# A change to a kernel

A Trainium2 kernel in raw Bass. Each change is traced through the code before it is run; then its result is given, and at the end why.

## The inputs

From the reference program:

~~~python
kernel_name = 'mk_gnn_resnorm_d2_gnn_r8_156d92'
~~~

The reference program's inputs, by name, type and shape:

~~~text
x: float32 [6250, 128]
src: int32 [106250]
dst: int32 [106250]
L0_gnn_W_in: float32 [128, 256]
L0_gnn_b_in: float32 [256]
L0_gnn_router_W: float32 [3, 512, 8]
L0_gnn_router_b: float32 [3, 8]
L0_gnn_weak_W: float32 [3, 4, 256, 256]
L0_gnn_weak_b: float32 [3, 4, 256]
L0_gnn_strong_W1: float32 [3, 4, 256, 512]
L0_gnn_strong_b1: float32 [3, 4, 512]
L0_gnn_strong_W2: float32 [3, 4, 512, 256]
L0_gnn_strong_b2: float32 [3, 4, 256]
L0_gnn_conf_W: float32 [3, 256, 1]
L0_gnn_conf_b: float32 [3, 1]
L0_gnn_W_out: float32 [256, 128]
L0_gnn_b_out: float32 [128]
L1_gnn_W1: float32 [128, 128]
L1_gnn_a_src1: float32 [4, 32]
L1_gnn_a_dst1: float32 [4, 32]
L1_gnn_b1: float32 [128]
L1_gnn_W2: float32 [128, 128]
L1_gnn_a_src2: float32 [1, 128]
L1_gnn_a_dst2: float32 [1, 128]
L1_gnn_b2: float32 [128]
~~~

## The kernel

This version passes the check below. Parts that the changes do not touch are left out, as marked.

~~~python
import concourse.bass as bass
from concourse import mybir
from contextlib import ExitStack
F32 = mybir.dt.float32
BF16 = mybir.dt.bfloat16
I32 = mybir.dt.int32
U32 = mybir.dt.uint32
ALU = mybir.AluOpType
ACT = mybir.ActivationFunctionType
AX = mybir.AxisListType
P = 128
N = 6250
E = 106250
GROUPS = -(-N // P)
NP = GROUPS * P
ET = 832
EP = ET * P
DUMMY = NP
IN, H, LAYERS = 128, 256, 3
LOOPS = 3750
NW, NS = 4, 4
NE = NW + NS
HEADS, HID = 4, 32
HC = HID + 1
GW = HEADS * HC + HEADS
SLOTS = 4
RING = 32
UNITS = RING // SLOTS
RUN = 64
COLS = GROUPS * RUN + RUN
UMAX = (E + GROUPS * 2 * SLOTS + RING) // SLOTS
CAP = UMAX * SLOTS + RUN
STRIDE = 22
HIST = 8
LOWEST = -1.5e38
DUMMY_SCORE = -1.0e38
EPS_LN = 1e-5
EPS_GAT = 1e-16
def w(eng, sem, value):
    if not (isinstance(value, int) and value <= 0):
        eng.wait_ge(sem, value)
def gnn_kernel(nc, x, src, dst, W_in, b_in, router_W, router_b, weak_W, weak_b, strong_W1, strong_b1,
               strong_W2, strong_b2, conf_W, conf_b, W_out, b_out, W1, a_src1, a_dst1, b1, W2, a_src2,
               a_dst2, b2, out):
    ctx = ExitStack()
    with ctx:
        def sb(name, shape, dt=F32):
            return ctx.enter_context(nc.sbuf_tensor(name, shape, dt))
        def sem(name):
            return ctx.enter_context(nc.semaphore(name))
        def dram(name, shape, dt=F32):
            return nc.dram_tensor(name, shape, dt, kind="Internal").ap()
# ... lines 53 to 56 left out
        PART_ROWS = (0, 32, 64)
        h_res = sb("h_res", [P, GROUPS, H])
        x_res = sb("x_res", [P, GROUPS, IN])
# ... lines 60 to 68 left out
        run_raw = wbuf[:, 0:GROUPS * RUN].bitcast(I32).rearrange("p (g k) -> p g k", k=RUN)
        slots_sb = wbuf[:, GROUPS * RUN:GROUPS * RUN + COLS].bitcast(I32)
# ... lines 71 to 109 left out
        cum_at = sb("cum_at", [1, GROUPS + 2], I32)
# ... lines 111 to 135 left out
        part = sb("part", [P, H])
        strong = [sb(f"strong{i}", [P, NS, 4, P]) for i in range(2)]
        weak = sb("weak", [P, NW, H])
        room = [t[:].rearrange("p s c n -> p (s c n)") for t in strong]
# ... lines 140 to 145 left out
        logit = sb("logit", [P, NE + 1])
        top = sb("top", [P, 8])
        top_at = sb("top_at", [P, 8], U32)
        top_f = sb("top_f", [P, 2])
        ex_in = sb("ex_in", [P, 2])
        ex = sb("ex", [P, 2])
        gate_n = sb("gate_n", [P, 4])
        gate_ab = sb("gate_ab", [P, 2, NE])
        gates = sb("gates", [P, NE])
        gates_t = [sb(f"gates_t{i}", [NE, P]) for i in range(2)]
        x1 = [sb(f"x1_{i}", [P, IN]) for i in range(2)]
        x1_t = [sb(f"x1_t{i}", [P, IN]) for i in range(2)]
        ln_st = sb("ln_st", [P, 6])
        ln_of = sb("ln_of", [P, 2])
        ln_mv = sb("ln_mv", [P, GROUPS, 2])
        ln_r = sb("ln_r", [P, 3, GROUPS])
        ad_cur = sb("ad_cur", [P, HEADS])
        score = sb("score", [P, SLOTS + 1, HEADS])
        m_new = sb("m_new", [P, HEADS])
        shifted = sb("shifted", [P, SLOTS + 1, HEADS])
        gacc = sb("gacc", [P, HEADS, HC])
        rden = sb("rden", [P, HEADS])
        def bank(name):
            return ctx.enter_context(nc.psum_tensor(name, [P, 512], F32))
        ps_w1 = [bank("ps_w1a"), bank("ps_w1b")]
        ps_weak = [bank("ps_weak_a"), bank("ps_weak_b")]
        ps_gate = bank("ps_gate")
        ps_moe = bank("ps_moe")
        ps_tr = bank("ps_tr")
        ps_sum = bank("ps_sum")
        acc = ps_sum[:, 0:H]
        s_const, s_ints, s_par, s_xin, s_dummy, s_wts = (sem(n) for n in (
            "s_const", "s_ints", "s_par", "s_xin", "s_dummy", "s_wts"))
        s_keys, s_1h, s_1h_used, s_hist, s_tot, s_pre, s_off, s_offT = (sem(n) for n in (
            "s_keys", "s_1h", "s_1h_used", "s_hist", "s_tot", "s_pre", "s_off", "s_offT"))
        s_bkt, s_bsum, s_bscan, s_below, s_base, s_own, s_rank, s_meta, s_scat, s_perm = (sem(n) for n in (
            "s_bkt", "s_bsum", "s_bscan", "s_below", "s_base", "s_own", "s_rank", "s_meta", "s_scat", "s_perm"))
        s_runs, s_hperm, s_xperm, s_degp, s_degT, s_kmax, s_cumP, s_cum, s_slots, s_slotst, s_long, s_longrun, s_longst = (sem(n) for n in (
            "s_runs", "s_hperm", "s_xperm", "s_degp", "s_degT", "s_kmax", "s_cumP", "s_cum", "s_slots",
            "s_slotst", "s_long", "s_longrun", "s_longst"))
        s_xc, s_xT, s_xTs, s_h0, s_h0s, s_h0st, s_prep, s_prepP = (sem(n) for n in (
            "s_xc", "s_xT", "s_xTs", "s_h0", "s_h0s", "s_h0st", "s_prep", "s_prepP"))
        gathered = [sem(f"gathered{u}") for u in range(UNITS)]
        staged = [sem(f"staged{h}") for h in range(2)]
        half_begun, arrived, round_gathered, ring_free, table_done = (sem(n) for n in (
            "half_begun", "arrived", "round_gathered", "ring_free", "table_done"))
        hcur_ready, agg_ready, opT_ready, opT_copied = sem("hcur_ready"), sem("agg_ready"), sem("opT_ready"), sem("opT_copied")
        logits_ready, logits_copied, top_ready, exp_ready, gates_ready = (sem(n) for n in (
            "logits_ready", "logits_copied", "top_ready", "exp_ready", "gates_ready"))
        w1_ready, relu_ready, gated, w2_ready = sem("w1_ready"), sem("relu_ready"), sem("gated"), sem("w2_ready")
        weak_ready, weak_copied, weak_added = sem("weak_ready"), sem("weak_copied"), sem("weak_added")
        bcast_ready, gatesT_ready, gatesT_copied, h_done = sem("bcast_ready"), sem("gatesT_ready"), sem("gatesT_copied"), sem("h_done")
        hout_ready, houtT_ready, houtT_copied, b_out_ready, z_ready, var_ready, rstd_ready = (sem(n) for n in (
            "hout_ready", "houtT_ready", "houtT_copied", "b_out_ready", "z_ready", "var_ready", "rstd_ready"))
        x1_ready, x1T_ready, x1T_copied, ones_set, row_ready, row_done = (sem(n) for n in (
            "x1_ready", "x1T_ready", "x1T_copied", "ones_set", "row_ready", "row_done"))
        shift_ready, p_ready, neg_ready, nexp_ready, z_done = (sem(n) for n in (
            "shift_ready", "p_ready", "neg_ready", "nexp_ready", "z_done"))
        s_out = sem("s_out")
        block = ctx.enter_context(nc.Block())
        n_par = [0]
        def units_of(eng, g):
            return (eng.value_load(cum[0:1, bass.ds(g, 1)], min_val=0, max_val=UMAX),
                    eng.value_load(cum[0:1, bass.ds(g + 1, 1)], min_val=2, max_val=UMAX))
        def all_units(eng):
            return eng.value_load(cum[0:1, GROUPS:GROUPS + 1], min_val=UNITS, max_val=UMAX)
        WT_DMAS = 2 * 2 + 4 + 1
        PAR_DMAS = 5 + 3 + 4 * LAYERS + 2 * (2 + 2 * HEADS)
        @block.sync
        def _(sp):
            sp.dma_start(dst_i[:], dst.rearrange("(p t) -> p t", p=P)).then_inc(s_ints, 16)
            sp.dma_start(x_res[:], x.rearrange("(g p) n -> p g n", p=P)).then_inc(s_xin, 16)
            sp.wait_ge(s_prep, 1)
            def par(o, i):
                sp.dma_start(o, i).then_inc(s_par, 16)
                n_par[0] += 1
# ... lines 222 to 255 left out
            sp.dma_start(perm[:], meta_tab.rearrange("(p g) c -> p g c", p=P)).then_inc(s_perm, 16)
            sp.wait_ge(s_slots, 1)
            sp.dma_start(slot_tab[:, 0:COLS], slots_sb).then_inc(s_slotst, 16)
            sp.wait_ge(s_long, 1)
            total = all_units(sp)
            bodies = total // UNITS
# ... lines 262 to 286 left out
        def _(pool):
# ... lines 288 to 328 left out
            for g in range(GROUPS):
                pool.indirect_dma_start(out=run_raw[:, g, :], out_offset=None, in_=src.rearrange("(a e) -> a e", a=1),
                                        in_offset=bass.IndirectOffsetOnAxis(ap=perm[:, g, 1:2], axis=1))\
                    .then_inc(gathered[UNITS - 1] if g < SLOTS else s_runs, 16)
            pool.wait_ge(s_h0st, 16 * GROUPS)
            for g in range(GROUPS):
                pool.indirect_dma_start(out=h_res[:, g, :], out_offset=None, in_=hidden_tab[0],
                                        in_offset=bass.IndirectOffsetOnAxis(ap=perm[:, g, 0:1], axis=0)).then_inc(s_hperm, 16)
            pool.wait_ge(s_slotst, 16)
            pool.wait_ge(s_cum, 1)
            most = pool.value_load(cum[0:1, GROUPS + 1:GROUPS + 2], min_val=1, max_val=E)
            with pool.If(most > RUN // SLOTS):
                with pool.Fori(0, GROUPS) as g:
# ... lines 342 to 345 left out
                    with pool.Fori(c0, c1) as c:
# ... lines 347 to 351 left out
                        pool.indirect_dma_start(out=long_raw[:], out_offset=None, in_=src.rearrange("(a e) -> a e", a=1),
                                                in_offset=bass.IndirectOffsetOnAxis(ap=long_idx[:, 0:1], axis=1)).then_inc(s_longrun, 16)
                        pool.wait_ge(s_longrun, c * 16 + 16)
                        nc.gpsimd.tensor_tensor(long_raw[:], long_raw[:], long_dummy[:], ALU.subtract)
                        pool.drain()
# ... lines 357 to 362 left out
                        pool.drain()
                        pool.dma_start(slot_tab[:, bass.ds(c * SLOTS, SLOTS)], long_raw[:]).then_inc(s_longst, 16)
                        nc.gpsimd.tensor_scalar(long_off[:, 0:1], long_off[:, 0:1], float(SLOTS), None, ALU.add)
                        nc.gpsimd.tensor_scalar(long_off[:, 1:2], long_off[:, 1:2], float(-SLOTS), None, ALU.add)
                        pool.wait_ge(s_longst, c * 16 + 16)
            pool.drain().then_inc(s_long, 1)
            pool.wait_ge(s_dummy, 16 * (LAYERS + 4))
            total = all_units(pool)
            bodies = total // UNITS
            for r in range(LAYERS + 2):
# ... lines 373 to 389 left out
                if r == LAYERS - 1:
                    for g in range(GROUPS):
                        pool.indirect_dma_start(out=x_res[:, g, :], out_offset=None, in_=x,
                                                in_offset=bass.IndirectOffsetOnAxis(ap=perm[:, g, 0:1], axis=0)).then_inc(s_xperm, 16)
                for g in range(GROUPS):
                    ids = bass.IndirectOffsetOnAxis(ap=perm[:, g, 0:1], axis=0)
                    if r < LAYERS - 1:
                        pool.wait_ge(h_done, r * GROUPS + g + 1)
                        pool.indirect_dma_start(out=hidden_tab[r + 1], out_offset=ids, in_=h_res[:, g, :], in_offset=None)\
                            .then_inc(table_done, 16)
# ... lines 400 to 410 left out
        def _(dve):
# ... lines 412 to 490 left out
            nc.vector.tensor_copy(deg_p[:], perm[:, :, 2])
            dve.drain().then_inc(s_degp, 1)
            nc.vector.tensor_copy(loop_cap[:], perm[:, :, 0])
            dve.drain()
# ... lines 495 to 499 left out
            nc.vector.reciprocal(rdeg[:], rdeg[:])
            dve.wait_ge(s_degT, 1)
            nc.vector.tensor_reduce(kmax[:], ps_tr[0:GROUPS, 256:384], AX.X, ALU.max)
            dve.drain()
# ... lines 504 to 507 left out
            nc.vector.tensor_copy(kmax[:], kmax_i[:])
            dve.drain().then_inc(s_kmax, 1)
            dve.wait_ge(s_cumP, 1)
            nc.vector.tensor_copy(cum_f[:, 0:GROUPS + 1], ps_sum[0:1, 128:128 + GROUPS + 1])
            nc.vector.tensor_reduce(cum_f[:, GROUPS + 1:GROUPS + 2], ps_sum[0:1, 256:256 + GROUPS], AX.X, ALU.max)
            dve.drain()
            nc.vector.tensor_copy(cum[:], cum_f[:])
            nc.vector.tensor_scalar(cum_at[:], cum_f[:], float(SLOTS), float(COLS - RUN), ALU.mult, ALU.min)
            dve.drain()
            nc.vector.tensor_scalar(cum[:, GROUPS:GROUPS + 1], cum_f[:, GROUPS:GROUPS + 1], float(UNITS - 1), None, ALU.add)
            dve.drain()
            nc.vector.tensor_scalar(cum[:, GROUPS:GROUPS + 1], cum[:, GROUPS:GROUPS + 1], UNITS.bit_length() - 1,
                                    UNITS.bit_length() - 1, ALU.logical_shift_right, ALU.logical_shift_left)
            dve.drain().then_inc(s_cum, 1)
            dve.wait_ge(s_h0s, GROUPS)
            nc.vector.tensor_tensor(run_m.rearrange("p (g k) -> p g k", k=RUN), iota[:, 0:RUN].unsqueeze(1).to_broadcast([P, GROUPS, RUN]),
                                    deg_p[:].unsqueeze(2).to_broadcast([P, GROUPS, RUN]), ALU.is_lt)
            dve.wait_ge(gathered[UNITS - 1], 16 * SLOTS)
            dve.wait_ge(s_runs, 16 * (GROUPS - SLOTS))
            nc.vector.tensor_scalar(run_f, run_raw.rearrange("p g k -> p (g k)"), float(-DUMMY), None, ALU.add)
            dve.drain()
            nc.vector.tensor_tensor(run_f, run_f, run_m, ALU.mult)
            dve.drain()
            nc.vector.tensor_scalar(run_raw.rearrange("p g k -> p (g k)"), run_f, float(DUMMY), None, ALU.add)
            with dve.Fori(0, GROUPS) as g:
                at = dve.value_load(cum_at[0:1, bass.ds(g, 1)], min_val=0, max_val=COLS - RUN)
                dve.drain()
                nc.vector.tensor_copy(slots_sb[:, bass.ds(at, RUN)], run_raw[:, bass.ds(g, 1), :].rearrange("p a k -> p (a k)"))
            dve.drain().then_inc(s_slots, 1)
            total = all_units(dve)
            def aggregate(r, g):
                n = g + r * GROUPS
                c0, c1 = units_of(dve, g)
                dve.drain()
                nc.vector.memset(acc, 0.0)
                with dve.Fori(total * r + c0, total * r + c1) as q:
                    dve.drain()
                    dve.wait_ge(arrived, q + (r + 2))
                    nc.vector.tensor_reduce(part[:], ring[:, bass.ds((q % UNITS) * SLOTS, SLOTS), :].rearrange("p s n -> p n s"),
                                            AX.X, ALU.add).then_inc(ring_free, 1)
                    dve.drain()
                    nc.vector.tensor_tensor(acc, acc, part[:], ALU.add)
                dve.drain()
                w(dve, opT_ready, n)
                nc.vector.tensor_scalar(agg[:], acc, rdeg[:, bass.ds(g, 1)], None, ALU.mult).then_inc(agg_ready, 1)
            def gate_experts(r, g, odd):
                n = g + r * GROUPS
                dve.wait_ge(bcast_ready, n + 1)
                for s in range(NS):
                    dve.wait_ge(relu_ready, n * NS + (s + 1))
                    nc.vector.tensor_tensor(strong[odd][:, s, :, :], strong[odd][:, s, :, :],
                                            ps_gate[:, s * P:(s + 1) * P].unsqueeze(1).to_broadcast([P, 4, P]), ALU.mult).then_inc(gated, 1)
                dve.wait_ge(weak_copied, n + 1)
                nc.vector.tensor_reduce(part[:], weak[:].rearrange("p e n -> p n e"), AX.X, ALU.add).then_inc(weak_added, 1)
                dve.drain()
                hg = h_res[:, bass.ds(g, 1), :].rearrange("p a n -> p (a n)")
                nc.vector.tensor_tensor(hg, hg, part[:], ALU.add)
            def add_strong(r, g):
                dve.drain()
                dve.wait_ge(w2_ready, g + (r * GROUPS + 1))
                hg = h_res[:, bass.ds(g, 1), :].rearrange("p a n -> p (a n)")
                nc.vector.tensor_tensor(hg, hg, ps_moe[:, 0:H], ALU.add).then_inc(h_done, 1)
            def choose(r, g):
                n = g + r * GROUPS
                dve.wait_ge(logits_copied, n + 1)
                nc.vector.tensor_scalar(ex_in[:, 1:2], logit[:, NE:NE + 1], -1.0, None, ALU.mult)
                nc.vector.max(top[:], logit[:, 0:NE])
                dve.drain()
                nc.vector.max_index(top_at[:], top[:], logit[:, 0:NE])
                nc.vector.tensor_tensor(ex_in[:, 0:1], top[:, 1:2], top[:, 0:1], ALU.subtract)
                dve.drain().then_inc(top_ready, 1)
                nc.vector.tensor_copy(top_f[:], top_at[:, 0:2])
                dve.drain()
                dve.wait_ge(exp_ready, n + 1)
                nc.vector.tensor_scalar(gate_n[:, 0:2], ex[:], 1.0, None, ALU.add)
                dve.drain()
                nc.vector.reciprocal(gate_n[:, 0:2], gate_n[:, 0:2])
                dve.drain()
                nc.vector.tensor_tensor(gate_n[:, 2:3], gate_n[:, 0:1], gate_n[:, 1:2], ALU.mult)
                dve.drain()
                nc.vector.tensor_tensor(gate_n[:, 3:4], gate_n[:, 2:3], ex[:, 0:1], ALU.mult)
                dve.drain()
                for k in range(2):
                    nc.vector.tensor_scalar(gate_ab[:, k, :], iota[:, 0:NE], top_f[:, k:k + 1], gate_n[:, 2 + k:3 + k], ALU.is_equal, ALU.mult)
                dve.drain()
                nc.vector.tensor_tensor(gates[:], gate_ab[:, 0, :], gate_ab[:, 1, :], ALU.add).then_inc(gates_ready, 1)
            dve.wait_ge(s_hperm, 16 * GROUPS)
            for r in range(LAYERS):
                def step(g, odd):
                    aggregate(r, g)
                    add_strong(r, g - 3)
                    gate_experts(r, g - 2, odd)
                    choose(r, g - 1)
                aggregate(r, 0)
                aggregate(r, 1)
                choose(r, 0)
                aggregate(r, 2)
                gate_experts(r, 0, 0)
                choose(r, 1)
                with dve.Fori(0, (GROUPS - 3) // 2) as i:
                    step(i * 2 + 3, 1)
                    step(i * 2 + 4, 0)
                add_strong(r, GROUPS - 3)
                gate_experts(r, GROUPS - 2, 1)
                choose(r, GROUPS - 1)
                gate_experts(r, GROUPS - 1, 0)
                add_strong(r, GROUPS - 2)
                add_strong(r, GROUPS - 1)
            def moments(g):
                dve.drain()
                nc.vector.bn_stats(ln_st[:], x_res[:, bass.ds(g, 1), :].rearrange("p a n -> p (a n)"))
                dve.drain()
                nc.vector.bn_aggr(ln_of[:], ln_st[:])
                dve.drain()
                nc.vector.tensor_copy(ln_mv[:, bass.ds(g, 1), :].rearrange("p a n -> p (a n)"), ln_of[:])
            def all_rstd(count):
                dve.drain()
                nc.vector.tensor_scalar(ln_r[:, 0, :], ln_mv[:, :, 1], EPS_LN, None, ALU.add).then_inc(var_ready, 1)
                dve.wait_ge(rstd_ready, count)
            nc.vector.memset(gat_rows, 1.0).then_inc(ones_set, 1)
            dve.wait_ge(s_xperm, 16 * GROUPS)
            def residual(g, odd):
                xg = x_res[:, bass.ds(g, 1), :].rearrange("p a n -> p (a n)")
                dve.wait_ge(b_out_ready, g + 1)
                nc.vector.tensor_tensor(xg, ps_weak[odd][:, 0:IN], xg, ALU.add).then_inc(z_ready, 1)
                moments(g)
            with dve.Fori(0, GROUPS // 2) as i:
                residual(i * 2, 0)
                residual(i * 2 + 1, 1)
            residual(GROUPS - 1, 0)
            all_rstd(1)
            def normalize(g, odd):
                xg = x_res[:, bass.ds(g, 1), :].rearrange("p a n -> p (a n)")
                return nc.vector.tensor_scalar(xg, xg, ln_mv[:, bass.ds(g, 1), 0:1].rearrange("p a n -> p (a n)"),
                                               ln_r[:, 2, bass.ds(g, 1)], ALU.subtract, ALU.mult)
            def x1_row(g, odd, before):
                if before:
                    dve.wait_ge(x1T_ready, g - 1)
                normalize(g, odd)
                dve.drain()
                nc.vector.tensor_copy(x1[odd][:], x_res[:, bass.ds(g, 1), :].rearrange("p a n -> p (a n)")).then_inc(x1_ready, 1)
            x1_row(0, 0, False)
            x1_row(1, 1, False)
            with dve.Fori(1, GROUPS // 2) as i:
                x1_row(i * 2, 0, True)
                x1_row(i * 2 + 1, 1, True)
            x1_row(GROUPS - 1, 0, True)
            for k in range(2):
                r = LAYERS + k
                def rows_of(unit):
                    return ring[:, bass.ds(unit % UNITS * SLOTS, SLOTS), 0:GW]
                def score_unit(q):
                    dve.wait_ge(arrived, total * LAYERS + q + (r + 2))
                    nc.vector.tensor_tensor(score[:, 0:SLOTS, :], rows_of(q)[:, :, GW - HEADS:GW],
                                            ad_cur[:].unsqueeze(1).to_broadcast([P, SLOTS, HEADS]), ALU.add)
                def leaky():
                    nc.vector.scalar_tensor_tensor(score[:, 0:SLOTS, :], score[:, 0:SLOTS, :], 0.2, score[:, 0:SLOTS, :], ALU.mult, ALU.max)
                def highest():
                    nc.vector.tensor_reduce(m_new[:], score[:].rearrange("p s h -> p h s"), AX.X, ALU.max)
                def shift():
                    nc.vector.tensor_tensor(shifted[:], score[:], m_new[:].unsqueeze(1).to_broadcast([P, SLOTS + 1, HEADS]), ALU.subtract)
                    dve.drain().then_inc(shift_ready, 1)
                    nc.vector.tensor_copy(score[:, SLOTS, :], m_new[:])
                def weigh(count, unit):
                    p = ps_gate[:, 0:(SLOTS + 1) * HEADS].rearrange("p (s h) -> p s h", h=HEADS)
                    dve.wait_ge(p_ready, count)
                    nc.vector.tensor_tensor(terms[:, SLOTS, :, :], gacc[:], p[:, SLOTS, :].unsqueeze(2).to_broadcast([P, HEADS, HC]), ALU.mult)
                    nc.vector.tensor_tensor(terms[:, 0:SLOTS, :, :], rows_of(unit)[:, :, 0:HEADS * HC].rearrange("p s (h c) -> p s h c", c=HC),
                                            p[:, 0:SLOTS, :].unsqueeze(3).to_broadcast([P, SLOTS, HEADS, HC]), ALU.mult).then_inc(ring_free, 1)
                def add_up():
                    nc.vector.tensor_reduce(gacc[:].rearrange("p h c -> p (h c)"), terms[:].rearrange("p s h c -> p (h c) s"), AX.X, ALU.add)
# ... lines 679 to 745 left out
            all_rstd(2)
            with dve.Fori(0, GROUPS) as g:
                normalize(g, 0).then_inc(z_done, 1)
        @block.scalar
        def _(act):
            act.wait_ge(s_prepP, 1)
            nc.scalar.activation(b1_t[:], ps_weak[0][:, 0:LAYERS * NS * 4], ACT.Copy)
            act.drain().then_inc(s_prepP, 1)
            for k in range(2):
                act.wait_ge(s_prepP, 3 + 4 * k)
                nc.scalar.activation(gat_wt[:], ps_weak[0][:, 128:256], ACT.Copy)
                act.drain().then_inc(s_prepP, 1)
                act.wait_ge(s_prepP, 5 + 4 * k)
                nc.scalar.activation(gat_w[k][:, P:P + 2 * HEADS], ps_weak[1][:, 0:2 * HEADS], ACT.Copy)
                act.drain().then_inc(s_prepP, 1)
            act.wait_ge(s_xin, 16)
            with act.Fori(0, GROUPS) as g:
                nc.scalar.activation(x1[0][:], x_res[:, bass.ds(g, 1), :].rearrange("p a n -> p (a n)"), ACT.Copy).then_inc(s_xc, 1)
                act.wait_ge(s_xT, g + 1)
                nc.scalar.activation(x1_t[0][:], ps_w1[0][:, 0:P], ACT.Copy).then_inc(s_xTs, 1)
                act.wait_ge(s_h0, g + 1)
                nc.scalar.activation(h_res[:, bass.ds(g, 1), :].rearrange("p a n -> p (a n)"), ps_w1[1][:, 0:H], ACT.Copy).then_inc(s_h0s, 1)
            def operands(r, g, odd):
                n = g + r * GROUPS
                if r == 0:
                    act.wait_ge(s_hperm, 16 * GROUPS)
                else:
                    act.wait_ge(h_done, g + ((r - 1) * GROUPS + 1))
                w(act, opT_ready, n)
                nc.scalar.activation(h_cur[0][:], h_res[:, bass.ds(g, 1), :].rearrange("p a n -> p (a n)"), ACT.Copy).then_inc(hcur_ready, 1)
                act.wait_ge(opT_ready, n + 1)
                w(act, logits_ready, n)
                nc.scalar.activation(h_t[0][:], ps_tr[:, 0:H], ACT.Copy)
                w(act, weak_ready, n - 1)
                nc.scalar.activation(agg_t[odd][:], ps_tr[:, H:2 * H], ACT.Copy).then_inc(opT_copied, 1)
            def logits(r, g):
                act.wait_ge(logits_ready, g + (r * GROUPS + 1))
                nc.scalar.activation(logit[:], ps_moe[:, H:H + NE + 1], ACT.Copy).then_inc(logits_copied, 1)
            def gate_exp(r, g):
                act.wait_ge(top_ready, g + (r * GROUPS + 1))
                nc.scalar.activation(ex[:], ex_in[:], ACT.Exp).then_inc(exp_ready, 1)
            def relu(r, g, odd, experts):
                n = g + r * GROUPS
                w(act, w2_ready, n - 1)
                for s in experts:
                    act.wait_ge(w1_ready, n * NS + (s + 1))
                    for c in range(4):
                        j = (r * NS + s) * 4 + c
                        last = nc.scalar.activation(strong[odd][:, s, c, :], ps_w1[s % 2][:, c * P:(c + 1) * P], ACT.Relu, bias=b1_t[:, j:j + 1])
                    last.then_inc(relu_ready, 1)
            def weak_relu(r, g, odd):
                n = g + r * GROUPS
                act.wait_ge(gatesT_ready, n + 1)
                w(act, w2_ready, n - 1)
                nc.scalar.activation(gates_t[odd][:], ps_moe[0:NE, 384:512], ACT.Copy).then_inc(gatesT_copied, 1)
                act.wait_ge(weak_ready, n + 1)
                act.wait_ge(gates_ready, n + 1)
                w(act, weak_added, n)
                for e in range(NW):
                    last = nc.scalar.activation(weak[:, e, :], ps_weak[e // 2][:, (e % 2) * H:(e % 2 + 1) * H], ACT.Relu, scale=gates[:, e:e + 1])
                last.then_inc(weak_copied, 1)
            for r in range(LAYERS):
                def step(g, odd):
                    operands(r, g, odd)
                    relu(r, g - 1, 1 - odd, (0, 1))
                    gate_exp(r, g - 1)
                    logits(r, g)
                    relu(r, g - 1, 1 - odd, (2, 3))
                    weak_relu(r, g - 1, 1 - odd)
                operands(r, 0, 0)
                logits(r, 0)
                relu(r, 0, 0, range(NS))
                operands(r, 1, 1)
                gate_exp(r, 0)
                logits(r, 1)
                weak_relu(r, 0, 0)
                step(2, 0)
                with act.Fori(0, (GROUPS - 3) // 2) as i:
                    step(i * 2 + 3, 1)
                    step(i * 2 + 4, 0)
                gate_exp(r, GROUPS - 1)
                relu(r, GROUPS - 1, 0, range(NS))
                weak_relu(r, GROUPS - 1, 0)
            def state(g, odd, before):
                act.wait_ge(h_done, g + (LAYERS - 1) * GROUPS + 1)
                if before:
                    act.wait_ge(houtT_ready, g - 1)
                nc.scalar.activation(h_cur[odd][:], h_res[:, bass.ds(g, 1), :].rearrange("p a n -> p (a n)"), ACT.Copy).then_inc(hout_ready, 1)
            def state_t(g, odd):
                act.wait_ge(houtT_ready, g + 1)
                nc.scalar.activation(h_t[odd][:], ps_w1[odd][:, 0:H], ACT.Copy).then_inc(houtT_copied, 1)
            state(0, 0, False)
            state(1, 1, False)
            state_t(0, 0)
            with act.Fori(1, GROUPS // 2) as i:
                state(i * 2, 0, True)
                state_t(i * 2 - 1, 1)
# ... lines 843 to 846 left out
            state_t(GROUPS - 1, 0)
            def all_rstd(count):
                act.wait_ge(var_ready, count)
                nc.scalar.activation(ln_r[:, 1, :], ln_r[:, 0, :], ACT.Ln)
                act.drain()
                nc.scalar.activation(ln_r[:, 2, :], ln_r[:, 1, :], ACT.Exp, scale=-0.5).then_inc(rstd_ready, 1)
            all_rstd(1)
            def table_operand(k, g, odd):
                act.wait_ge(x1T_ready, g + (k * GROUPS + 1))
                nc.scalar.activation(x1_t[odd][:], ps_w1[odd][:, 0:P], ACT.Copy).then_inc(x1T_copied, 1)
            def table_row(k, g, odd):
                act.wait_ge(row_ready, g + (k * GROUPS + 1))
                row = gat_rows[:, bass.ds(g, 1), :].rearrange("p a n -> p (a n)")
                nc.scalar.activation(row[:, 0:HEADS * HC].rearrange("p (h c) -> p h c", c=HC)[:, :, 0:HID],
                                     ps_weak[odd][:, 0:P].rearrange("p (h c) -> p h c", c=HID), ACT.Copy)
                nc.scalar.activation(row[:, GW - HEADS:GW], ps_weak[odd][:, P:P + HEADS], ACT.Copy)
                nc.scalar.activation(ad[k][:, bass.ds(g, 1), :].rearrange("p a n -> p (a n)"), ps_weak[odd][:, P + HEADS:P + 2 * HEADS], ACT.Copy)
                act.drain().then_inc(row_done, 1)
# ... lines 865 to 873 left out
            def weights(k, g):
                c0, c1 = units_of(act, g)
                with act.Fori(total * k + c0, total * k + c1) as q:
                    act.wait_ge(shift_ready, q + 1)
                    nc.scalar.activation(ps_gate[:, 0:(SLOTS + 1) * HEADS], shifted[:].rearrange("p s h -> p (s h)"), ACT.Exp).then_inc(p_ready, 1)
            def elu_exp(g):
                act.wait_ge(neg_ready, g + 1)
                nc.scalar.activation(y_exp[:], y_neg[:], ACT.Exp).then_inc(nexp_ready, 1)
# ... lines 882 to 899 left out
        def _(pe):
            mm = nc.tensor.matmul
            pe.wait_ge(s_const, 1)
            pe.wait_ge(s_par, 16 * PAR_DMAS)
            nc.tensor.transpose(ps_weak[0][:, 0:LAYERS * NS * 4], b1_rows[:], ident[0:LAYERS * NS * 4, 0:LAYERS * NS * 4]).then_inc(s_prepP, 1)
            for k in range(2):
                pe.wait_ge(s_prepP, 2 + 4 * k)
                nc.tensor.transpose(ps_weak[0][:, 128:256], gat_w[k][:, 0:P], ident[:]).then_inc(s_prepP, 1)
                pe.wait_ge(s_prepP, 4 + 4 * k)
                mm(ps_weak[1][:, 0:2 * HEADS], gat_wt[:], gat_a[k][:], start=True, stop=True).then_inc(s_prepP, 1)
            pe.wait_ge(s_prepP, 10)
            def count(i, half):
                pe.wait_ge(s_1h, i * 2 + (half + 1))
                for t in range(HIST):
                    last = mm(ps_sum[0:GROUPS, 0:P], hi1h[:, half, t, :], lo1h[:, half, t, :], start=False, stop=False)
                last.then_inc(s_1h_used, 1)
# ... lines 916 to 941 left out
            for g in range(GROUPS):
# ... lines 943 to 945 left out
                mm(own, tri_b[:], bucket1h[:, g, :], start=False, stop=True).then_inc(s_own, 1)
            pe.wait_ge(s_degp, 1)
            nc.tensor.transpose(ps_tr[0:GROUPS, 256:384], deg_p[:], ident[:]).then_inc(s_degT, 1)
            pe.wait_ge(s_kmax, 1)
            mm(ps_sum[0:1, 128:128 + GROUPS + 1], kmax[:], tri[0:GROUPS, 0:GROUPS + 1], start=True, stop=True)
            nc.tensor.transpose(ps_sum[0:1, 256:256 + GROUPS], kmax[:], ident[0:GROUPS, 0:GROUPS]).then_inc(s_cumP, 1)
            def operands(r, g):
                n = g + r * GROUPS
                pe.wait_ge(hcur_ready, n + 1)
                w(pe, opT_copied, n)
                nc.tensor.transpose(ps_tr[:, 0:P], h_cur[0][:, 0:P], ident[:])
                nc.tensor.transpose(ps_tr[:, P:H], h_cur[0][:, P:H], ident[:])
                pe.wait_ge(agg_ready, n + 1)
                nc.tensor.transpose(ps_tr[:, H:H + P], agg[:, 0:P], ident[:])
                nc.tensor.transpose(ps_tr[:, H + P:2 * H], agg[:, P:H], ident[:]).then_inc(opT_ready, 1)
            def router(r, g, odd):
                n = g + r * GROUPS
                w(pe, h_done, n - 2)
                w(pe, gatesT_copied, n - 1)
                pe.wait_ge(opT_copied, n + 1)
                lg = ps_moe[:, H:H + NE + 1]
                mm(lg, ones_row[:], rt_b[:, r, :], start=True, stop=False)
                for k in range(2):
                    mm(lg, h_t[0][:, k * P:(k + 1) * P], rt_w[:, r, k, :], start=False, stop=False)
                for k in range(2):
                    last = mm(lg, agg_t[odd][:, k * P:(k + 1) * P], rt_w[:, r, 2 + k, :], start=False, stop=k == 1)
                last.then_inc(logits_ready, 1)
            def strong_first(r, g, odd, experts):
                n = g + r * GROUPS
                for s in experts:
                    w(pe, relu_ready, n * NS + (s - 1))
                    for c in range(4):
                        for k in range(2):
                            last = mm(ps_w1[s % 2][:, c * P:(c + 1) * P], w1_w[:, k, s, c * P:(c + 1) * P],
                                      agg_t[odd][:, k * P:(k + 1) * P], start=k == 0, stop=k == 1)
                    last.then_inc(w1_ready, 1)
            def gates_transposed(r, g, more):
                n = g + r * GROUPS
                pe.wait_ge(gates_ready, n + 1)
                if more:
                    pe.wait_ge(logits_copied, n + 2)
                nc.tensor.transpose(ps_moe[0:NE, 384:512], gates[:], ident[:]).then_inc(gatesT_ready, 1)
            def weak_experts(r, g, odd):
                n = g + r * GROUPS
                w(pe, weak_copied, n)
                for j in range(2):
                    mm(ps_weak[j][:], ones_b[:], wk_parts[:, r, j * 512:(j + 1) * 512], start=True, stop=False)
                    for k in range(2):
                        last = mm(ps_weak[j][:], agg_t[odd][:, k * P:(k + 1) * P], wk_w[:, k, j * 512:(j + 1) * 512], start=False, stop=k == 1)
                last.then_inc(weak_ready, 1)
            def broadcast(r, g):
                n = g + r * GROUPS
                w(pe, gated, n * NS)
                for s in range(NS):
                    last = mm(ps_gate[:, s * P:(s + 1) * P], gates[:, NW + s:NW + s + 1].to_broadcast([P, P]), ident[:], start=True, stop=True)
                last.then_inc(bcast_ready, 1)
            def second(r, g, odd, more):
                n = g + r * GROUPS
                pe.wait_ge(gatesT_copied, n + (2 if more else 1))
                w(pe, h_done, n)
                mm(ps_moe[:, 0:H], gates_t[odd][:], b2_w[:], start=True, stop=False)
                for s in range(NS):
                    pe.wait_ge(gated, n * NS + (s + 1))
                    for c in range(4):
                        last = mm(ps_moe[:, 0:H], strong[odd][:, s, c, :], w2_w[:, c, s, :], start=False, stop=s == NS - 1 and c == 3)
                last.then_inc(w2_ready, 1)
            for r in range(LAYERS):
                def step(g, odd):
                    operands(r, g)
                    strong_first(r, g - 1, 1 - odd, (0, 1))
                    router(r, g, odd)
                    strong_first(r, g - 1, 1 - odd, (2, 3))
                    gates_transposed(r, g - 1, True)
                    weak_experts(r, g - 1, 1 - odd)
                    second(r, g - 2, odd, True)
                    broadcast(r, g - 1)
                pe.wait_ge(s_wts, 16 * WT_DMAS * (r + 1))
                operands(r, 0)
                router(r, 0, 0)
                strong_first(r, 0, 0, range(NS))
                weak_experts(r, 0, 0)
                operands(r, 1)
                router(r, 1, 1)
                gates_transposed(r, 0, True)
                broadcast(r, 0)
                step(2, 0)
                with pe.Fori(0, (GROUPS - 3) // 2) as i:
                    step(i * 2 + 3, 1)
                    step(i * 2 + 4, 0)
                strong_first(r, GROUPS - 1, 0, range(NS))
                gates_transposed(r, GROUPS - 1, False)
                weak_experts(r, GROUPS - 1, 0)
                broadcast(r, GROUPS - 1)
                second(r, GROUPS - 2, 1, True)
                second(r, GROUPS - 1, 0, False)
            def state_t(g, odd, before):
                pe.wait_ge(hout_ready, g + 1)
                if before:
                    pe.wait_ge(houtT_copied, g - 1)
                nc.tensor.transpose(ps_w1[odd][:, 0:P], h_cur[odd][:, 0:P], ident[:])
                nc.tensor.transpose(ps_w1[odd][:, P:H], h_cur[odd][:, P:H], ident[:]).then_inc(houtT_ready, 1)
            def project(g, odd, before):
                if before:
                    pe.wait_ge(z_ready, g - 1)
                mm(ps_weak[odd][:, 0:IN], ones_row[:], b_out_r[:], start=True, stop=False)
                pe.wait_ge(houtT_copied, g + 1)
                for k in range(2):
                    last = mm(ps_weak[odd][:, 0:IN], h_t[odd][:, k * P:(k + 1) * P], w_out[:, k, :], start=False, stop=k == 1)
                last.then_inc(b_out_ready, 1)
            state_t(0, 0, False)
            state_t(1, 1, False)
            project(0, 0, False)
            state_t(2, 0, True)
            project(1, 1, False)
            with pe.Fori(1, GROUPS // 2) as i:
                state_t(i * 2 + 1, 1, True)
                project(i * 2, 0, True)
# ... lines 1063 to 1065 left out
            def table_operand(k, g, odd, before):
                n = g + k * GROUPS
                pe.wait_ge(x1_ready, n + 1)
                if before:
                    pe.wait_ge(x1T_copied, n + 1 - before)
                nc.tensor.transpose(ps_w1[odd][:, 0:P], x1[odd][:], ident[:]).then_inc(x1T_ready, 1)
            def table_row(k, g, odd, before):
                n = g + k * GROUPS
                pe.wait_ge(x1T_copied, n + 1)
                if before:
                    pe.wait_ge(row_done, n + 1 - before)
                mm(ps_weak[odd][:, 0:P + 2 * HEADS], x1_t[odd][:], gat_w[k][:], start=True, stop=True).then_inc(row_ready, 1)
            pe.wait_ge(z_ready, GROUPS)
            table_operand(0, 0, 0, 0)
            table_operand(0, 1, 1, 0)
# ... lines 1081 to 1092 left out
_INS = ['x', 'src', 'dst', 'L0_gnn_W_in', 'L0_gnn_b_in', 'L0_gnn_router_W', 'L0_gnn_router_b', 'L0_gnn_weak_W', 'L0_gnn_weak_b',
# ... lines 1094 to 1096 left out
def kernel(**inputs):
# ... lines 1098 to 1102 left out
    for name in _INS:
# ... lines 1104 to 1111 left out
        args.append(nc.dram_tensor(f"in_{name}", a.shape, mybir.dt.from_np(a.dtype), kind="ExternalInput").ap())
    args.append(nc.dram_tensor("out", (NP, IN), F32, kind="ExternalOutput").ap())
# ... lines 1114 to 1117 left out
~~~

## The check

Each version is built for the chip and then run in the instruction-level simulator with its race detector on. The run must end, and the outputs must be finite and agree with the reference within bounds. A version can fail by a data race, a semaphore race, a deadlock, NaN or inf, wrong values, a read of memory that it has not written, or a refusal by the build. The simulator fills memory that was never written with NaN and refuses most reads of bytes that still belong to an earlier tile. The race detector takes semaphore waits and drains, with what follows from them, as order. Queue order serves between TensorE's matmuls and transposes, except in the row-tile case below; on another engine it does not order a compute instruction's write after an earlier compute instruction's read, whatever the distance. It also counts as data races, when nothing orders them, two engines on one PSUM bank and 32-partition quadrant, reads included; two matmuls from different row tiles of one tiling mode into one bank and quadrant; and two Pool instructions in which different Q7 cores both read or both write the same 16 partitions, the cores being counted from each operand's start partition. A wait on an engine's compute instruction covers its earlier compute instructions. Most reads of SBUF or PSUM bytes last written under another tensor's name are refused, padding included.

## Change 1, to the kernel above

~~~diff
--- before.py
+++ after.py
@@ -155,8 +155,8 @@
         gates_t = [sb(f"gates_t{i}", [NE, P]) for i in range(2)]
         x1 = [sb(f"x1_{i}", [P, IN]) for i in range(2)]
         x1_t = [sb(f"x1_t{i}", [P, IN]) for i in range(2)]
-        ln_st = sb("ln_st", [P, 6])
-        ln_of = sb("ln_of", [P, 2])
+        ln_st = sb("ln_st", [P, 2, 6])
+        ln_of = sb("ln_of", [P, 2, 2])
         ln_mv = sb("ln_mv", [P, GROUPS, 2])
         ln_r = sb("ln_r", [P, 3, GROUPS])
         ad_cur = sb("ad_cur", [P, HEADS])
@@ -180,8 +180,8 @@
             "s_keys", "s_1h", "s_1h_used", "s_hist", "s_tot", "s_pre", "s_off", "s_offT"))
         s_bkt, s_bsum, s_bscan, s_below, s_base, s_own, s_rank, s_meta, s_scat, s_perm = (sem(n) for n in (
             "s_bkt", "s_bsum", "s_bscan", "s_below", "s_base", "s_own", "s_rank", "s_meta", "s_scat", "s_perm"))
-        s_runs, s_hperm, s_xperm, s_degp, s_degT, s_kmax, s_cumP, s_cum, s_slots, s_slotst, s_long, s_longrun, s_longst = (sem(n) for n in (
-            "s_runs", "s_hperm", "s_xperm", "s_degp", "s_degT", "s_kmax", "s_cumP", "s_cum", "s_slots",
+        s_runs, s_hperm, s_xperm, s_degp, s_degT, s_kmax, s_cumP, s_cum, s_compact, s_slots, s_slotst, s_long, s_longrun, s_longst = (sem(n) for n in (
+            "s_runs", "s_hperm", "s_xperm", "s_degp", "s_degT", "s_kmax", "s_cumP", "s_cum", "s_compact", "s_slots",
             "s_slotst", "s_long", "s_longrun", "s_longst"))
         s_xc, s_xT, s_xTs, s_h0, s_h0s, s_h0st, s_prep, s_prepP = (sem(n) for n in (
             "s_xc", "s_xT", "s_xTs", "s_h0", "s_h0s", "s_h0st", "s_prep", "s_prepP"))
@@ -529,10 +529,15 @@
             nc.vector.tensor_tensor(run_f, run_f, run_m, ALU.mult)
             dve.drain()
             nc.vector.tensor_scalar(run_raw.rearrange("p g k -> p (g k)"), run_f, float(DUMMY), None, ALU.add)
-            with dve.Fori(0, GROUPS) as g:
+            dve.drain().then_inc(s_compact, 1)
+            def compact(g):
                 at = dve.value_load(cum_at[0:1, bass.ds(g, 1)], min_val=0, max_val=COLS - RUN)
-                dve.drain()
-                nc.vector.tensor_copy(slots_sb[:, bass.ds(at, RUN)], run_raw[:, bass.ds(g, 1), :].rearrange("p a k -> p (a k)"))
+                dve.wait_ge(s_compact, g + 1)
+                nc.vector.tensor_scalar(slots_sb[:, bass.ds(at, RUN)], run_raw[:, bass.ds(g, 1), :].rearrange("p a k -> p (a k)"),
+                                        0.0, None, ALU.add).then_inc(s_compact, 1)
+            with dve.Fori(0, GROUPS // 2) as i:
+                compact(i * 2)
+            compact(GROUPS - 1)
             dve.drain().then_inc(s_slots, 1)
             total = all_units(dve)
             def aggregate(r, g):
@@ -595,9 +600,9 @@
             for r in range(LAYERS):
                 def step(g, odd):
                     aggregate(r, g)
-                    add_strong(r, g - 3)
                     gate_experts(r, g - 2, odd)
                     choose(r, g - 1)
+                    add_strong(r, g - 3)
                 aggregate(r, 0)
                 aggregate(r, 1)
                 choose(r, 0)
@@ -607,34 +612,41 @@
                 with dve.Fori(0, (GROUPS - 3) // 2) as i:
                     step(i * 2 + 3, 1)
                     step(i * 2 + 4, 0)
-                add_strong(r, GROUPS - 3)
                 gate_experts(r, GROUPS - 2, 1)
                 choose(r, GROUPS - 1)
+                add_strong(r, GROUPS - 3)
                 gate_experts(r, GROUPS - 1, 0)
                 add_strong(r, GROUPS - 2)
                 add_strong(r, GROUPS - 1)
             def moments(g):
                 dve.drain()
-                nc.vector.bn_stats(ln_st[:], x_res[:, bass.ds(g, 1), :].rearrange("p a n -> p (a n)"))
-                dve.drain()
-                nc.vector.bn_aggr(ln_of[:], ln_st[:])
-                dve.drain()
-                nc.vector.tensor_copy(ln_mv[:, bass.ds(g, 1), :].rearrange("p a n -> p (a n)"), ln_of[:])
+                nc.vector.bn_stats(ln_st[:, 0, :], x_res[:, bass.ds(g, 1), :].rearrange("p a n -> p (a n)"))
+                dve.drain()
+                nc.vector.bn_aggr(ln_of[:, 0, :], ln_st[:, 0, :])
+                dve.drain()
+                nc.vector.tensor_copy(ln_mv[:, bass.ds(g, 1), :].rearrange("p a n -> p (a n)"), ln_of[:, 0, :])
             def all_rstd(count):
                 dve.drain()
                 nc.vector.tensor_scalar(ln_r[:, 0, :], ln_mv[:, :, 1], EPS_LN, None, ALU.add).then_inc(var_ready, 1)
                 dve.wait_ge(rstd_ready, count)
             nc.vector.memset(gat_rows, 1.0).then_inc(ones_set, 1)
             dve.wait_ge(s_xperm, 16 * GROUPS)
-            def residual(g, odd):
-                xg = x_res[:, bass.ds(g, 1), :].rearrange("p a n -> p (a n)")
-                dve.wait_ge(b_out_ready, g + 1)
-                nc.vector.tensor_tensor(xg, ps_weak[odd][:, 0:IN], xg, ALU.add).then_inc(z_ready, 1)
-                moments(g)
+            def residual(g, count):
+                for k in range(count):
+                    dve.wait_ge(b_out_ready, g + (k + 1))
+                    xg = x_res[:, bass.ds(g + k, 1), :].rearrange("p a n -> p (a n)")
+                    nc.vector.tensor_tensor(xg, ps_weak[k][:, 0:IN], xg, ALU.add).then_inc(z_ready, 1)
+                dve.drain()
+                for k in range(count):
+                    nc.vector.bn_stats(ln_st[:, k, :], x_res[:, bass.ds(g + k, 1), :].rearrange("p a n -> p (a n)"))
+                dve.drain()
+                for k in range(count):
+                    nc.vector.bn_aggr(ln_of[:, k, :], ln_st[:, k, :])
+                dve.drain()
+                nc.vector.tensor_copy(ln_mv[:, bass.ds(g, count), :], ln_of[:, 0:count, :])
             with dve.Fori(0, GROUPS // 2) as i:
-                residual(i * 2, 0)
-                residual(i * 2 + 1, 1)
-            residual(GROUPS - 1, 0)
+                residual(i * 2, 2)
+            residual(GROUPS - 1, 1)
             all_rstd(1)
             def normalize(g, odd):
                 xg = x_res[:, bass.ds(g, 1), :].rearrange("p a n -> p (a n)")
@@ -765,6 +777,12 @@
                 nc.scalar.activation(x1_t[0][:], ps_w1[0][:, 0:P], ACT.Copy).then_inc(s_xTs, 1)
                 act.wait_ge(s_h0, g + 1)
                 nc.scalar.activation(h_res[:, bass.ds(g, 1), :].rearrange("p a n -> p (a n)"), ps_w1[1][:, 0:H], ACT.Copy).then_inc(s_h0s, 1)
+            act.wait_ge(s_cum, 1)
+            with act.Fori(0, GROUPS // 2) as i:
+                at = act.value_load(cum_at[0:1, bass.ds(i * 2 + 1, 1)], min_val=0, max_val=COLS - RUN)
+                act.wait_ge(s_compact, i * 2 + 2)
+                nc.scalar.activation(slots_sb[:, bass.ds(at, RUN)], run_raw[:, bass.ds(i * 2 + 1, 1), :].rearrange("p a k -> p (a k)"),
+                                     ACT.Copy).then_inc(s_compact, 1)
             def operands(r, g, odd):
                 n = g + r * GROUPS
                 if r == 0:
@@ -809,8 +827,8 @@
                     operands(r, g, odd)
                     relu(r, g - 1, 1 - odd, (0, 1))
                     gate_exp(r, g - 1)
+                    relu(r, g - 1, 1 - odd, (2, 3))
                     logits(r, g)
-                    relu(r, g - 1, 1 - odd, (2, 3))
                     weak_relu(r, g - 1, 1 - odd)
                 operands(r, 0, 0)
                 logits(r, 0)
@@ -819,7 +837,11 @@
                 gate_exp(r, 0)
                 logits(r, 1)
                 weak_relu(r, 0, 0)
-                step(2, 0)
+                relu(r, 1, 1, range(NS))
+                operands(r, 2, 0)
+                gate_exp(r, 1)
+                logits(r, 2)
+                weak_relu(r, 1, 1)
                 with act.Fori(0, (GROUPS - 3) // 2) as i:
                     step(i * 2 + 3, 1)
                     step(i * 2 + 4, 0)
@@ -981,7 +1003,6 @@
                     last.then_inc(w1_ready, 1)
             def gates_transposed(r, g, more):
                 n = g + r * GROUPS
-                pe.wait_ge(gates_ready, n + 1)
                 if more:
                     pe.wait_ge(logits_copied, n + 2)
                 nc.tensor.transpose(ps_moe[0:NE, 384:512], gates[:], ident[:]).then_inc(gatesT_ready, 1)
@@ -995,6 +1016,7 @@
                 last.then_inc(weak_ready, 1)
             def broadcast(r, g):
                 n = g + r * GROUPS
+                pe.wait_ge(gates_ready, n + 1)
                 w(pe, gated, n * NS)
                 for s in range(NS):
                     last = mm(ps_gate[:, s * P:(s + 1) * P], gates[:, NW + s:NW + s + 1].to_broadcast([P, P]), ident[:], start=True, stop=True)
@@ -1012,13 +1034,12 @@
             for r in range(LAYERS):
                 def step(g, odd):
                     operands(r, g)
-                    strong_first(r, g - 1, 1 - odd, (0, 1))
+                    strong_first(r, g - 1, 1 - odd, range(NS))
                     router(r, g, odd)
-                    strong_first(r, g - 1, 1 - odd, (2, 3))
+                    broadcast(r, g - 1)
                     gates_transposed(r, g - 1, True)
                     weak_experts(r, g - 1, 1 - odd)
                     second(r, g - 2, odd, True)
-                    broadcast(r, g - 1)
                 pe.wait_ge(s_wts, 16 * WT_DMAS * (r + 1))
                 operands(r, 0)
                 router(r, 0, 0)
@@ -1026,16 +1047,22 @@
                 weak_experts(r, 0, 0)
                 operands(r, 1)
                 router(r, 1, 1)
+                broadcast(r, 0)
                 gates_transposed(r, 0, True)
-                broadcast(r, 0)
-                step(2, 0)
+                strong_first(r, 1, 1, range(NS))
+                operands(r, 2)
+                router(r, 2, 0)
+                broadcast(r, 1)
+                gates_transposed(r, 1, True)
+                weak_experts(r, 1, 1)
+                second(r, 0, 0, True)
                 with pe.Fori(0, (GROUPS - 3) // 2) as i:
                     step(i * 2 + 3, 1)
                     step(i * 2 + 4, 0)
                 strong_first(r, GROUPS - 1, 0, range(NS))
+                broadcast(r, GROUPS - 1)
                 gates_transposed(r, GROUPS - 1, False)
                 weak_experts(r, GROUPS - 1, 0)
-                broadcast(r, GROUPS - 1)
                 second(r, GROUPS - 2, 1, True)
                 second(r, GROUPS - 1, 0, False)
             def state_t(g, odd, before):
~~~

### Trace

1. Diff in order.
 - `ln_st` and `ln_of` gain a middle dimension of 2.
 - A new semaphore `s_compact` is added.
 - The copy into `slots_sb` is split: even groups on DVE as `tensor_scalar`, odd groups on ACT.
 - The DVE `step` and epilogue move `add_strong(g - 3)` after `choose`; this touches `ps_moe`, `gates`, `h_res` and `h_done`.
 - `moments` indexes slot 0, and `residual` handles two groups at a time.
 - ACT `step` puts `relu` (2,3) before `logits`, and the prologue `step(2, 0)` is expanded.
 - PE: the `gates_ready` wait moves from `gates_transposed` to `broadcast`. `broadcast` moves ahead of `gates_transposed`, and `strong_first` runs all four experts before `router`.

2. Is the `slots_sb` chain ordered, given that each 64-column run overlaps its neighbours? GROUPS = 49. The drain after the `run_raw` write makes `s_compact` 1. DVE g=0 waits 1 and makes it 2. ACT g=1 waits `i * 2 + 2` = 2 and makes it 3. DVE g=2 waits 3. In the middle, ACT g=25 (i=12) waits 26. ACT g=47 waits 48 and makes it 49, and `compact(48)` waits 49. Each value has exactly one possible increment, and each increment follows the previous wait, so two incrementing engines make no semaphore race.

3. Are the ACT operands legal and written? `cum_at` is written before the drain that increments `s_cum`, and ACT has `act.wait_ge(s_cum, 1)`. `run_raw` is behind the first `s_compact` drain. The values are ids up to 6272, exact in fp32, so the int32 Copy on ACT and `+ 0.0` on DVE keep them. `s_slots` follows `compact(48)`, which has waited for ACT's g=47, so the SP store is covered. ACT reaches its loop after all `s_h0s` increments, which DVE needs, and no cycle appears.

4. Does `residual(g, 2)` deadlock or race? The first trip waits `b_out_ready` 1 and then 2. `project(2, 0, True)` waits `z_ready` 1, which comes from the first add. `project(g)` waits `z_ready` g-1, the add that read the same `ps_weak[odd]` bank. The adds are drained before `bn_stats`. Slots k=0 and k=1 are disjoint, and drains separate the stats, the aggregate and the copy. The next trip's stats follow a drain that comes after the aggregates. The tail `residual(48, 1)` uses slot 0 and `ps_weak[0]`, the even bank.

5. Does the reordered steady step deadlock? Take g=10 with r=0.
 - PE: `operands(10)`; `strong_first(9)`, whose s=2 and s=3 need `relu_ready` of s=0 and s=1; `router(10)` waits `h_done` 8, which is `add_strong(7)`; then `broadcast(9)`.
 - DVE: `aggregate(10)`, `gate_experts(8)`, `choose(9)`, `add_strong(7)`.
 - ACT: `operands(10)`, relu 0,1 of 9, `gate_exp(9)`, relu 2,3, `logits(10)`.
 `choose(9)` needs `logits_copied` 10 from ACT step 9, and `exp_ready` 10 from `gate_exp(9)`, which stands before `logits(10)`. `add_strong(7)` needs `w2_ready` 8 from `second(7)` in PE step 9. So `router(10)` is released and there is no cycle.

6. Is `gates` still protected? At every printed site `broadcast(g)` stands directly before `gates_transposed(g)` on PE, so the moved wait covers the transpose's read. Rewriting `gates` in `choose(g-1)` follows `gate_experts(g-2)`, which waits `bcast_ready` and `weak_copied`. `weak_relu` waited for `gatesT_ready` before incrementing `weak_copied`, so all the old readers have finished.

7. Is `ps_moe` free of a two-engine overlap in the steady step? The bank holds columns 0:256 (second layer), 256 onward (logits) and 384:512 (gates transpose). `add_strong` has DVE read `ps_moe[:, 0:H]` on all partitions, so any PE write to rows 0–31 of this bank must be ordered against it. At g=10, `router(10)` waits `h_done` ≥ 8, so `add_strong(7)` has finished before the router, the transpose of 9 and `second(8)` write. `add_strong(8)` comes after `w2_ready` 9, and `router(11)` waits for it. Inside the loop the bank is clean between this DVE read and the later PE writes: `w(pe, h_done, n - 2)` in `router` does the work.

8. Is it clean after the loop, where no router stands? The last loop trip is i=22, with steps 47 and 48. PE step 48 ends with `second(46)`, giving `w2_ready` 47 for r=0. The PE epilogue is then `strong_first(48)`, `broadcast(48)`, `gates_transposed(48, False)`. The DVE epilogue is now `gate_experts(47)`, `choose(48)`, `add_strong(46)`.

9. What makes the transpose of 48 wait for `add_strong(46)`?
 - `broadcast(48)` waits `gates_ready` 49, incremented by the last instruction of `choose(48)`, which now precedes `add_strong(46)`. It also waits `gated` 192, from `gate_experts(47)`, earlier still.
 - `gates_transposed` with `more` False has no wait of its own.
 - The last `h_done` wait on PE was in `router(48)`: `n - 2` = 46, meaning `add_strong(45)`.
 - `strong_first(48)` waits only on `relu_ready`, and ACT's `relu(48)` waits `w2_ready` 47, the finish of the matmul and not of the DVE read.
 - `second(47)` does wait `h_done` 47, but it stands after the transpose.
 Nothing therefore orders the PE write `ps_moe[0:NE, 384:512]` after the DVE read of `ps_moe[:, 0:H]` for group 46. Before the change, `add_strong(GROUPS - 3)` preceded `choose(48)`, so `gates_ready` 49 carried that order.

10. Could the reverse order hold, with the read after the write? `add_strong(46)` waits only `w2_ready` 47, already given before the transpose. The columns are disjoint, yet the Trainium skill's PSUM page says that a TensorE write and a VectorE read on the same bank and 32-partition quadrant collide whatever the columns. NE = 8 rows lie in quadrant 0, which the DVE read covers.

11. Is anything else met in the prologue? ACT `relu(1, 1, range(NS))` meets PE `strong_first(1)` before `operands(2)`. `agg_t[0]` for group 2 waits `weak_ready` 1, given by `weak_experts(0)`, after which PE no longer needs group 0's copy. `second(0)` waits `gatesT_copied` 2, given by `weak_relu(1)`. These close.

12. Weighing: slot compaction, the moments and the steady loop hold. The epilogue of each layer, first at r=0, leaves the group-48 gates transpose and the group-46 `add_strong` unordered on one bank and quadrant. The detector judges by order, so this does not depend on timing. The forecast is a data race on `ps_moe`, met at the end of the first layer.

Verdict before the run: it fails with a data race (chance of passing: 4 in 100).

### Result

The version failed with a data race.

~~~text
PsumBankConflict: PSUM bank conflict (core 0): PE WRITE(ps_moe) and the earlier DVE READ(ps_moe) both use PSUM bank 5, partitions 0-31, and nothing orders them: the earlier instruction is DVE instruction #1914 and engine PE is only synchronized with DVE instructions through #1913.
Prior Instruction I-3779 : DVE TensorTensor wait:S[w2_ready]>=47 out=[dt.float32@h_res_set+11776:[[12544, 128], [1, 256]]] in=[dt.float32@h_res_set+11776:[[12544, 128], [1, 256]], dt.float32@ps_moe_set:[[512, 128], [1, 256]]] op=AluOpType.add  update:S[h_done]++1
Current Instruction I-7610 :  PE Matmult out=[dt.float32@ps_moe_set+384:[[512, 8], [1, 128]]] in=[dt.float32@ident_set:[[128, 128], [1, 128]], dt.float32@gates_set:[[8, 128], [1, 8]]] start_tensor_calc=True stop_tensor_calc=True is_transpose=True tile_size=(128, 32) tile_position=(0, 0)  update:S[gatesT_ready]++1
~~~

## Trying a fix

Step 9 found this fault: DVE #1914 is `add_strong(46)`, reading `ps_moe` after `w2_ready` 47; PE knows only #1913, the `gates_ready` 49 of `choose(48)`. The transpose of 48 must also wait for `h_done` 47, `n - 1`. A wait there keeps the change's new DVE order.

~~~diff
--- before.py
+++ after.py
@@ -1006,4 +1006,6 @@
                 if more:
                     pe.wait_ge(logits_copied, n + 2)
+                else:
+                    pe.wait_ge(h_done, n - 1)
                 nc.tensor.transpose(ps_moe[0:NE, 384:512], gates[:], ident[:]).then_inc(gatesT_ready, 1)
             def weak_experts(r, g, odd):
~~~

With `more` False the transpose now waits for `h_done` 47, 96 and 145 in the three layers, each the end of `add_strong(46)`. That add needs `choose(48)` and `w2_ready` of group 46, both independent of this transpose, so no cycle appears. `second(47)` already needs the same count. Other sites keep `router` as their guard. The remaining risk is a later fault that the first hid, in the residual pass or left-out lines. Chance of passing: 88 in 100.

The patched version passed the check.

The run confirms that the wait for `h_done` 47 orders the pair and closes no cycle; the patched version was not run on a chip. It cures the fault and keeps every line of the change, giving up the overlap of the group-46 add with the group-48 transpose and `weak_experts(48)`. "Other sites keep `router` as their guard" is false for `gates_transposed(0)` after the first layer: there `agg_ready` in `operands(r, 0)` covers the preceding layer's last add.

## Why change 1 failed

The deciding rule comes from the message and the Trainium skill's PSUM page: two engines on one bank and quadrant collide even at disjoint columns. In the passing kernel `add_strong(r, GROUPS - 3)` stood before `choose(48)`, so the `gates_ready` wait covered the read as well. That page reports error status and wrong read data on trn2, so a run on the chip risks both whenever the two accesses overlap.

On a chip. The failing version was not run there.

The trace in hindsight. Step 9 decided it by going through the PE waits before the group-48 transpose, and step 10 supplied the bank-and-quadrant rule; the conclusions of both hold. Recounted: 49 groups, last trip i=22 with steps 47 and 48, and `gated` 48 × 4 = 192.

One sentence of step 9 is false: the last `h_done` wait on PE before the transpose is not in `router(48)` but in `second(46)`, whose `w(pe, h_done, n)` stands later in step 48. It too asks for only 46, so the conclusion is unchanged.

The patched version keeps the `slots_sb` split, the paired `residual` and the new prologue, and it passed, so the doubts closed in steps 2 to 6 and 11 stand up in the simulator.

To carry over. When a PSUM read is moved past the instruction whose semaphore a later PE write to that bank waits on, recheck that order in the loop's epilogue too, where the steady step's other waits (here the one in `router`) are absent.
